# A change to a kernel

A Trainium2 kernel in raw Bass. Each change is traced through the code before it is run; then its result is given, and at the end why.

## The inputs

The reference program's inputs, by name, type and shape:

~~~text
L0_attn_x: float32 [8, 256, 128]
L0_attn_W_in: float32 [256, 128]
L0_attn_W_conv: float32 [128, 1, 4]
L0_attn_b_conv: float32 [128]
L0_attn_W_xproj: float32 [32, 128]
L0_attn_W_dt: float32 [128, 128]
L0_attn_b_dt: float32 [128]
L0_attn_A_log: float32 [128, 16]
L0_attn_ln_gamma: float32 [128]
L0_attn_ln_beta: float32 [128]
L0_attn_W_out: float32 [128, 128]
L0_attn_b_out: float32 [128]
L0_ffn_gate_w: float32 [8, 128]
L0_ffn_gate_up_w: float32 [8, 1024, 128]
L0_ffn_down_w: float32 [8, 128, 512]
~~~

## The kernel

This version passes the check below. Parts that the changes do not touch are left out, as marked.

~~~python
from contextlib import ExitStack
import concourse.bass as bass
from concourse import mybir
ALU = mybir.AluOpType
ACT = mybir.ActivationFunctionType
AX = mybir.AxisListType
F32 = mybir.dt.float32
F32R = mybir.dt.float32r
BF16 = mybir.dt.bfloat16
I32 = mybir.dt.int32
I16 = mybir.dt.int16
U32 = mybir.dt.uint32
P = 128
B, L, D = 8, 256, 128
T = B * L
C = T // P
GROUPS, GC = 4, C // 4
GT = GC * P
E, F, TOPK = 8, 512, 2
FC = F // P
J = TOPK * C
# ... lines 22 to 35 stand in the diff
TAPS = 4
PAD = TAPS
BLEN = L + PAD
# ... lines 39 to 46 left out
POOL_DELTA_AT, POOL_GATE_AT = 11, 12
Y_BANK = (0, 1, 7, 6)
# ... lines 49 to 62 stand in the diff
K_IDENT, K_CENTRE, K_GATE = 0, P, 2 * P
K_FIRST = K_GATE + E
K_TRI = K_FIRST + 8
K_IOTA = K_TRI + P // 2
K_TILES = K_IOTA + P * JQ // 2
K_BLOCK = K_TILES + NT * JQ // 2
K_TILE = K_BLOCK + J // 2
K_P = K_TILE + NT
K_SEL = K_P + 1
K_ORDER = K_SEL + 2 * N
K_COLS = K_ORDER + E
# ... lines 74 to 80 left out
def past(value):
    return not isinstance(value, int) or value > 0
# ... lines 83 to 91 left out
def within(t):
    return not isinstance(t, int) or t < NT
def macaron_block(nc, x_in, experts_in, consts_in, vectors_in, mats_in, out):
    with ExitStack() as ctx:
        def sb(name, shape, dt=F32):
            return ctx.enter_context(nc.sbuf_tensor(name, shape, dt))
        def sem(name):
            return ctx.enter_context(nc.semaphore(name))
        xn_dram = [nc.dram_tensor(f"xn_rows_{l}", (T, D), F32).ap() for l in range(2)]
        y_dram = [nc.dram_tensor(f"expert_rows_{l}", (TOPK * T, D), F32).ap() for l in range(2)]
        ps = ctx.enter_context(nc.psum_tensor("ps", [P, 8, 512], F32))
        consts = sb("consts", [P, K_COLS])
        vectors = sb("vectors", [P, V_COLS])
        mats = sb("mats", [P, M_COLS])
        ident = consts[:, K_IDENT:K_IDENT + P]
        tri_b = consts[:, K_TRI:K_IOTA].bitcast(BF16)
# ... lines 108 to 122 stand in the diff
        beta_b = sb("beta_b", [P, P])
        centred_gate = sb("centred_gate", [P, E])
        neg_a = sb("neg_a", [P, N])
        x = sb("x", [P, C, D])
        xn = sb("xn", [P, C, D])
        xnT = sb("xnT", [P, B, BLEN])
        stats = sb("stats", [P, C, 6])
        mv = sb("mv", [P, C, 2])
        var_e = sb("var_e", [P, C])
        rstd = sb("rstd", [P, C])
        yrstd = sb("yrstd", [P, C])
        var_y = sb("var_y", [P, C])
        shift = sb("shift", [P, C])
        neg_mean = sb("neg_mean", [P, C])
# ... lines 137 to 139 left out
        first = sb("first", [P, C])
# ... lines 141 to 153 left out
        slot = sb("slot", [P, C, E])
# ... lines 155 to 163 left out
        at_ids = at_tile + J * NT // 2
        in_row = shared[:, at_row:at_tile].bitcast(BF16).rearrange("p (a r j) -> p a r j", a=PAIRS, j=JQ)
        in_tile = shared[:, at_tile:at_ids].bitcast(BF16).rearrange("p (a t j) -> p a t j", a=PAIRS, t=NT)
        ids_rhs = shared[:, at_ids:at_ids + J * NT].bitcast(BF16).rearrange(
            "p (v a t j) -> p v a t j", v=2, a=PAIRS, t=NT)
        put_f = sb("put_f", [P, NT])
        put_i = sb("put_i", [P, NT], I32)
        get_i = sb("get_i", [P, NT], I32)
        le_end = sb("le_end", [P, NT, E])
# ... lines 173 to 183 stand in the diff
        ybuf = [rows.rearrange("p (c k d) -> p c k d", k=TOPK, c=GC) for rows in
                [ring_space[:, i * TOPK * GT:(i + 1) * TOPK * GT] for i in range(3)] + [gate[:, 0:TOPK * GT]]]
        delta = xn[:].rearrange("p c d -> p (c d)")
# ... lines 187 to 190 left out
        soft = hidden[:, 2, :]
        rings = ring_space[:, 0:6 * GT].rearrange("p (r t) -> p r t", r=6)
        out_scaled = shared[:, 0:4 * GT].rearrange("p (q t) -> p q t", q=GROUPS)
        bx, hs = [rings[:, 0], rings[:, 1], gelu[:, 0], gelu[:, 1]], rings[:, 2:6]
# ... lines 195 to 210 stand in the diff
        logits_ready, ldiff_ready, e2_ready = sem("logits_ready"), sem("ldiff_ready"), sem("e2_ready")
        half_w_ready = sem("half_w_ready")
        picked_ready, prefix_ready = sem("picked_ready"), sem("prefix_ready")
        onehot_ready, onehot_used = sem("onehot_ready"), sem("onehot_used")
        in_tile_ready, rows_ready = sem("in_tile_ready"), sem("rows_ready")
# ... lines 216 to 225 stand in the diff
        x_moved = sem("x_moved")
        conv_done, z_done, silu_done, gate_ready = sem("conv_done"), sem("z_done"), sem("silu_done"), sem("gate_ready")
# ... lines 228 to 243 left out
        def y_bank(q):
            if isinstance(q, int):
                return ps[:, 7 - q % 2, :]
            return ps[:, bass.ds(q + 5, 1), :].rearrange("p o t -> p (o t)")
        def next_bank(q):
            if isinstance(q, int):
                return ps[:, 7 - (q + 1) % 2, :]
            return ps[:, bass.ds(q * -1 + 8, 1), :].rearrange("p o t -> p (o t)")
        def group_cols(q):
            return slice(q * GT, (q + 1) * GT) if isinstance(q, int) else bass.ds(q * GT, GT)
# ... lines 254 to 263 stand in the diff
            else:
                engine.wait_ge(out_added, g - POOL_ADDS + 1)
        def add_output(engine, q, done):
            engine.wait_ge(out_scaled_s, q + 1)
            engine.tensor_tensor(x[:, grp(q), :].rearrange("p c d -> p (c d)"),
                                 x[:, grp(q), :].rearrange("p c d -> p (c d)"), out_scaled[:, q],
                                 ALU.add).then_inc(done, 1)
# ... lines 271 to 283 stand in the diff
                for g in range(GROUPS):
# ... lines 285 to 292 stand in the diff
                    sp.wait_ge(scattered[r], 16 * (l + 1) * PER_SLOT[r])
                for g in range(GROUPS):
                    sp.dma_start(ybuf[g], y_rows[:, grp(g)]).then_inc(y_loaded[g], 16)
            for g in range(GROUPS):
                sp.wait_ge(x_moved, GROUPS + g + 1)
                sp.dma_start(out[:, grp(g), :], x[:, grp(g), :]).then_inc(stored, 16)
            sp.wait_ge(stored, 16 * GROUPS)
        @block.gpsimd
        def _(pool):
# ... lines 302 to 311 left out
            def rsqrt(s, g, groups=1):
# ... lines 313 to 328 stand in the diff
                pool.tensor_tensor(yrstd[:, v], var_y[:, v], neg_half[:, v], ALU.pow).then_inc(yrstd_ready, 1)
            def ffn(l):
                t0 = l * NT
                def get(t):
                    r = t % RING
                    if t >= RING:
                        pool.wait_ge(x_turned, t0 + t - RING + 1)
                    pool.indirect_dma_start(
                        out=xg[:, r, :], out_offset=None, in_=xn_dram[l],
                        in_offset=bass.IndirectOffsetOnAxis(ap=get_i[:, t:t + 1].bitcast(U32), axis=0),
                        bounds_check=T - 1, oob_is_err=False).then_inc(gathered[r], 16)
                def put(t):
                    pool.wait_ge(y_ready, t0 + t + 1)
# ... lines 342 to 350 left out
                for t in range(RING, NT + PUT_AFTER):
                    if t < NT:
# ... lines 353 to 355 left out
            def mamba():
                rsqrt(1, 0)
                rsqrt(1, 1)
# ... lines 359 to 365 stand in the diff
                    pool.tensor_tensor(delta[:, group_cols(q)], delta[:, group_cols(q)], soft, ALU.add
                                       ).then_inc(delta_ready, 1)
                def gate_delta(q):
                    pool.tensor_tensor(gate[:, group_cols(q)], gate[:, group_cols(q)], delta[:, group_cols(q)], ALU.mult
# ... lines 370 to 380 left out
                def step(k, n, ring_new):
# ... lines 382 to 385 left out
                    pool.tensor_tensor(hc[:, n % 4, :], hs[:, n % 4, :], c_row[:, n % 4, :],
                                       ALU.mult).then_inc(hc_ready, 1)
# ... lines 388 to 391 left out
                with pool.Fori(1, GROUPS - 1) as q:
                    for n in range(N):
                        before(q, n)
                        step(q * N + n, n, False)
# ... lines 396 to 409 stand in the diff
            rsqrt_y(1)
# ... lines 411 to 414 left out
            for g in range(GROUPS):
                rsqrt(2, g)
                mean_shift(2, g)
            ffn(1)
        @block.scalar
        def _(act):
            def copy_turned(s, g):
                act.wait_ge(xn_turned, s * GROUPS + g + 1)
                nc.scalar.copy(batch_pair(g), ps[:, TURN_BANK + g % 2, :].rearrange("p (b t) -> p b t", b=2)
# ... lines 424 to 430 stand in the diff
                    i = nc.scalar.activation(xn[:, c, :], x[:, c, :], ACT.Identity, bias=shift[:, c:c + 1],
                                             scale=rstd[:, c:c + 1])
                i.then_inc(xn_ready, 1)
            def scale_output(q):
                act.wait_ge(yrstd_ready, q + 1)
                act.wait_ge(out_done, q + 1)
                for c in range(GC):
                    i = nc.scalar.activation(out_scaled[:, q, c * P:(c + 1) * P], ps[:, 2 + q, c * P:(c + 1) * P],
                                             ACT.Copy, scale=yrstd[:, q * GC + c:q * GC + c + 1])
                i.then_inc(out_scaled_s, 1)
            def scale_experts(l, g):
                act.wait_ge(y_loaded[g], 16 * (l + 1))
                act.wait_ge(half_w_ready, l + 1)
                for c in range(GC):
                    i = nc.scalar.activation(ybuf[g][:, c, 0, :], ybuf[g][:, c, 0, :], ACT.Copy,
                                             scale=half_w[:, 0, g * GC + c:g * GC + c + 1])
                i.then_inc(y_scaled, 1)
            def load_table(function, i):
                nc.scalar.activation(table_use[:, i:i + 1], consts[:, 0:1], function)
            def row_ids(l):
                act.wait_ge(in_tile_ready, l + 1)
                nc.scalar.activation(ids_rhs[:, 1], in_tile[:], ACT.Copy, scale=consts[:, K_P:K_P + 1]).then_inc(rows_ready, 1)
            def second_weight(l):
                act.wait_ge(ldiff_ready, l + 1)
# ... lines 455 to 489 stand in the diff
                    if q >= 2:
# ... lines 491 to 493 left out
                def bc_hi(q, bank):
                    nc.scalar.copy(bc[:, group_cols(q)], bank[0:BCR]).then_inc(bc_hi_done, 1)
                def dt_abs(q, bank):
                    nc.scalar.activation(soft, bank, ACT.Abs, bias=vectors[:, V_BDT:V_BDT + 1])
                def dt_positive(q, bank):
# ... lines 499 to 528 left out
                nc.scalar.copy(conv_w[:].rearrange("p a b -> p (a b)"), ps[:, SETUP_BANK[0], :]).then_inc(setup_copied, 1)
                act.wait_ge(setup_mm, 2)
                nc.scalar.copy(out_w[:], ps[:, SETUP_BANK[1], 0:P]).then_inc(setup_copied, 1)
# ... lines 532 to 558 left out
                def copy_c(k, n, first, ring_new):
# ... lines 560 to 564 left out
                    nc.scalar.copy(c_row[:, n % 4, :], ps[:, 2 + n % 2, :]).then_inc(c_copied, 1)
# ... lines 566 to 580 left out
                for n in range(N):
# ... lines 582 to 612 stand in the diff
            nc.scalar.activation(neg_a[:], vectors[:, V_ALOG:V_ALOG + N], ACT.Exp).then_inc(act_order, 1)
# ... lines 614 to 634 left out
        def _(pe):
            def keep_clock(n, bank=SPARE_BANK):
                for _ in range(n):
                    pe.matmul(ps[:, bank, :], ones_b[:], spread(ones_b[:], 1, [P, F // P, P]), start=True, stop=True)
            def turn_group(s, g):
# ... lines 640 to 647 left out
                rows = xn if s == 1 else x
# ... lines 649 to 666 stand in the diff
            def logits(l, g):
                pe.wait_ge(xnT_ready, 2 * l * GROUPS + g + 1)
                for c in range(GC):
                    at = 2 * g + c // 2, PAD + (c % 2) * P
                    m = pe.matmul(ps[:, LOGITS_BANK, (g * GC + c) * E:(g * GC + c + 1) * E],
                                  xnT[:, at[0], at[1]:at[1] + P], centred_gate[:], start=True, stop=True)
# ... lines 673 to 689 left out
            def setup():
                pe.wait_ge(consts_ready, 1)
                for k in range(TAPS):
                    m = pe.transpose(ps[:, SETUP_BANK[0], k * P:(k + 1) * P], conv_rows[:, k, :], ident)
                m.then_inc(setup_mm, 1)
                pe.matmul(ps[:, SETUP_BANK[1], 0:P], consts[:, K_CENTRE:K_CENTRE + P], out_g[:],
                          start=True, stop=True).then_inc(setup_mm, 1)
                pe.matmul(ps[:, SETUP_BANK[2], 0:P], beta_b[:], mats[:, M_OUT:M_OUT + D],
                          start=True, stop=True).then_inc(setup_mm, 1)
            def ffn(l):
                t0 = l * NT
# ... lines 701 to 738 stand in the diff
                    pe.reg_load(weights_reg[slot % UNROLL], weights_i[0:1, bass.ds(t, 1)])
                def weights_at(slot, width):
                    return pe.snap(weights_reg[slot % UNROLL], min_val=0, max_val=E - 1) * width
                if l:
                    keep_clock(6)
                pe.wait_ge(index_ready, l + 1)
                keep_clock(8 if l else 4, GATE_BANK[1])
# ... lines 746 to 772 stand in the diff
                def convolve(q):
# ... lines 774 to 811 left out
                def spread_b(q, n, first=False):
                    if not first:
                        pe.wait_ge(bx_ready, q * N + n - 1)
                    pe.matmul(ps[:, n % 2, :], sel_r[0:BCR, n:n + 1].to_broadcast([BCR, P]),
                              bc[0:BCR, bass.ds(q * GT, GT)], start=True, stop=True).then_inc(b_spread, 1)
                def spread_c(q, n, first=False):
                    if not first:
                        pe.wait_ge(c_copied, q * N + n - 1)
                    pe.matmul(ps[:, 2 + n % 2, :], sel_r[0:BCR, N + n:N + n + 1].to_broadcast([BCR, P]),
                              bc[0:BCR, bass.ds(q * GT, GT)], start=True, stop=True).then_inc(c_spread, 1)
# ... lines 822 to 903 left out
            keep_clock(12, START_BANK)
            pe.wait_ge(consts_in_s, 16)
            centre_gate()
            for g in range(GROUPS + 1):
# ... lines 908 to 910 left out
                    pe.wait_ge(centred_copied, 1)
# ... lines 912 to 924 stand in the diff
            keep_clock(10)
# ... lines 926 to 928 left out
        def _(dve):
# ... lines 930 to 934 left out
            def statistics(rows, g, ready_sem, var=var_e, negate=False):
# ... lines 936 to 943 left out
                dve.tensor_scalar(var[:, grp(g)], mv[:, grp(g), 1], EPS, None, ALU.add).then_inc(ready_sem, 1)
            def input_statistics(g, negate=False):
                statistics(lambda c: x[:, g * GC + c, :], g, var_ready, negate=negate)
            def normalise(s, g):
                dve.wait_ge(rstd_ready, s * GROUPS + g + 1)
                if s:
                    dve.wait_ge(xn_stored[g], 16)
                for c in range(g * GC, (g + 1) * GC):
                    i = dve.tensor_scalar(xn[:, c, :], x[:, c, :], mv[:, c, 0:1], rstd[:, c:c + 1],
                                          ALU.subtract, ALU.mult)
                i.then_inc(xn_ready, 1)
            def route(l):
                shape = [P, C, E]
                rows = ps[:, LOGITS_BANK, 0:C * E].rearrange("p (c e) -> p c e", e=E)
                def take(rows, k):
                    chain(dve.tensor_reduce(best[:, k], rows, AX.X, ALU.max))
                    chain(dve.tensor_tensor(at_best[:], rows, spread(best[:, k], 2, shape), ALU.is_equal))
                    chain(dve.tensor_tensor(place[:], at_best[:], spread(consts[:, K_ORDER:K_ORDER + E], 1, shape), ALU.mult))
                    chain(dve.tensor_reduce(first[:], place[:], AX.X, ALU.min))
                    chain(dve.tensor_tensor(top[:, k], place[:], spread(first[:], 2, shape), ALU.is_equal))
                dve.wait_ge(logits_ready, (l + 1) * GROUPS)
                take(rows, 0)
                chain(dve.scalar_tensor_tensor(out=second_lg[:], in0=top[:, 0], scalar=FAR, in1=rows,
                                               op0=ALU.mult, op1=ALU.add))
# ... lines 968 to 976 stand in the diff
                with nc.allow_low_precision(reason="whole numbers up to 5000"):
                    chain(dve.tensor_scalar(ntile[:], counts, float(P - 1), None, ALU.add))
                chain(dve.tensor_scalar(ntile[:], ntile[:], -P, None, ALU.bitwise_and))
                chain(dve.tensor_tensor_scan(tile_end[:], ones_f[:], ntile[:], 0.0, ALU.mult, ALU.add))
                chain(dve.tensor_tensor(base[:], tile_end[:], ntile[:], ALU.subtract))
                chain(dve.tensor_tensor(slot[:], spread(base[:], 1, [P, C, E]),
                                        ps[:, 3, 0:C * E].rearrange("p (c e) -> p c e", e=E), ALU.add))
                chain(dve.tensor_tensor(prod[:], top[:], spread(slot[:], 1, [P, TOPK, C, E]), ALU.mult))
# ... lines 985 to 997 left out
                dve.wait_ge(rstd_ready, (2 * l + 1) * GROUPS)
                dve.tensor_tensor(ldiff[:], ldiff_raw[:], rstd[:], ALU.mult).then_inc(ldiff_ready, 1)
# ... lines 1000 to 1002 left out
                chain(dve.tensor_scalar(put_f[:], ps[:, 4, NT:2 * NT], float(J), float(J * P), ALU.mult, ALU.add))
                chain(dve.tensor_tensor(put_i[:], put_f[:], ps[:, 4, 0:NT], ALU.add))
                dve.tensor_scalar(get_i[:], put_i[:], 1, T - 1, ALU.logical_shift_right, ALU.bitwise_and).then_inc(index_ready, 1)
                chain(dve.tensor_reduce(exp_f[:], le_end[:], AX.X, ALU.add))
                dve.tensor_scalar(weights_i[:], exp_f[:], float(E - 1), None, ALU.min).then_inc(experts_ready, 1)
            def second_weights(l):
                dve.wait_ge(e2_ready, l + 1)
                chain(dve.tensor_scalar(den[:], e2[:], 1.0, None, ALU.add))
                chain(dve.reciprocal(den[:], den[:]))
# ... lines 1012 to 1021 stand in the diff
                for k in range(TAPS):
                    dve.tensor_scalar(conv_rows[:, k, :], mats[:, M_INX:M_INX + D], vectors[:, V_CONV + k:V_CONV + k + 1],
                                      None, ALU.mult)
                dve.tensor_scalar(out_g[:], mats[:, M_OUT:M_OUT + D], vectors[:, V_GAMMA:V_GAMMA + 1], None, ALU.mult)
                dve.tensor_copy(beta_b[:], vectors[:, V_BETA:V_BETA + 1].to_broadcast([P, P])).then_inc(consts_ready, 1)
                dve.wait_ge(setup_mm, 3)
                dve.tensor_tensor(out_c[:], ps[:, SETUP_BANK[2], 0:P], mats[:, M_BOUT:M_BOUT + D], ALU.add
# ... lines 1029 to 1048 stand in the diff
                    if past(l * PER_SLOT[r] + n):
# ... lines 1050 to 1064 stand in the diff
            def add_experts(l, g):
                dve.wait_ge(y_loaded[g], 16 * (l + 1))
                for c in range(GC):
                    at = g * GC + c
                    i = dve.scalar_tensor_tensor(out=x[:, at, :], in0=ybuf[g][:, c, 1, :], scalar=half_w[:, 1, at:at + 1],
                                                 in1=x[:, at, :], op0=ALU.mult, op1=ALU.add)
# ... lines 1071 to 1073 left out
                dve.tensor_tensor(x[:, grp(g), :], x[:, grp(g), :], ybuf[g][:, :, 0, :], ALU.add).then_inc(x_moved, 1)
                dve.wait_ge(x_moved, l * GROUPS + g + 1)
            def mamba():
                def gate_product(q):
                    dve.wait_ge(silu_done, q + 1)
                    dve.wait_ge(z_done, q + 1)
                    dve.tensor_tensor(gate[:, q * GT:(q + 1) * GT], ps[:, Z_BANK + q % 2, :], silu[:, q % 2, :],
                                      ALU.mult).then_inc(gate_ready, 1)
                def bc_lo(q, bank):
                    dve.wait_ge(bc_hi_done, q + 1)
                    part = bc[0:2 * N, group_cols(q)]
                    dve.tensor_tensor(part, bank[0:2 * N], part.bitcast(F32), ALU.subtract).then_inc(bc_ready, 1)
# ... lines 1086 to 1103 left out
                dve.tensor_tensor(gate[:, 0:GT], gate[:, 0:GT], delta[:, 0:GT], ALU.mult).then_inc(dg_ready, 1)
                for bank in range(2):
                    gate_product(2 + bank)
                    dve.wait_ge(gate_ready, 3 + bank)
                    dve.memset(ps[:, DECAY_BANK + bank, 0:GT:L], 0.0).then_inc(decay_padded, 1)
                def y_add(q, bank=None):
                    dve.wait_ge(hc_summed, (q + 1) * N)
                    at = xnT[:, bass.ds(q * 2, 2), PAD:BLEN]
                    dve.tensor_tensor(at, (y_bank(q) if bank is None else bank).rearrange("p (b t) -> p b t", b=2), at,
                                      ALU.add).then_inc(yT_ready, 1)
                def b_times_input(q, n, ring_new=False):
# ... lines 1115 to 1117 left out
                    dve.tensor_tensor(bx[n % 4], ps[:, n % 2, :], gate[:, bass.ds(q * GT, GT)],
                                      ALU.mult).then_inc(bx_ready, 1)
                def scan(q, n, first):
# ... lines 1121 to 1125 left out
                    dve.tensor_tensor_scan(hs[:, n % 4, :], ps[:, DECAY_BANK + n % 2, :], bx[n % 4], 0.0,
                                           ALU.mult, ALU.add).then_inc(h_ready, 1)
# ... lines 1128 to 1166 left out
                input_statistics(0, True)
                add_output(dve, 2, out_added)
                add_output(dve, 3, out_added)
                wait_output_added(dve, 1)
                input_statistics(1, True)
# ... lines 1172 to 1187 stand in the diff
            setup()
            mamba()
# ... lines 1190 to 1194 left out
_INS = ["x_rows", "experts", "consts", "vectors", "mats"]
# ... lines 1196 to 1239 left out
~~~

## The check

Each version is built for the chip and then run in the instruction-level simulator with its race detector on. The run must end, and the outputs must be finite and agree with the reference within bounds. A version can fail by a data race, a semaphore race, a deadlock, NaN or inf, wrong values, a read of memory that it has not written, or a refusal by the build. The simulator fills memory that was never written with NaN and refuses most reads of bytes that still belong to an earlier tile.

## Change 1, to the kernel above

~~~diff
--- before.py
+++ after.py
@@ -22,14 +22,14 @@
 NT = (T * TOPK - E) // P + E
 RING = 6
 UNROLL = 6
-HEAD, TAIL = 7, 2
+HEAD, TAIL = 6, 3
 LOOPS = (NT - TAIL - HEAD) // UNROLL
-TURN_AHEAD, TURN_H_AFTER, DOWN_AFTER = 2, 1, 2
-assert TURN_AHEAD == 2 and TURN_AHEAD <= TAIL and DOWN_AFTER <= HEAD
+TURN_AHEAD, DOWN_AFTER = 2, 2
+X_SLOTS, W_SLOTS, H_SLOTS = 3, 3, 3
+assert TURN_AHEAD == 2 and TURN_AHEAD < TAIL and DOWN_AFTER <= HEAD
 PUT_AFTER = RING + TURN_AHEAD + DOWN_AFTER
 PER_SLOT = tuple(len(range(r, NT, RING)) for r in range(RING))
 HALVES = slice(0, F // 2), slice(F // 2, F)
-GATE_AND_UP = slice(0, F), slice(F, 2 * F)
 GU = 2 * F
 WCOLS = GU + FC * D
 N = 16
@@ -49,14 +49,12 @@
 TURN_BANK = 0
 LOGITS_BANK = 2
 CENTRED_BANK = 6
-BY_PE, BY_DVE = (1, 2, 3, 4), (0, 5, 6, 7)
+WITH_ROWS = 6
 FAR = -3e38
 START_BANK = 7
-ACT_GROUPS = 1, 0, GROUPS
 POOL_ADDS = 2
-X_BANK, GATE_BANK, UP_BANK, HT_BANK, RESULT_BANK = 0, (1, 3), (2, 6), 7, (4, 5)
+X_BANK, GATE_BANK, UP_BANK, RESULT_BANK = (0, 7), (1, 3), (2, 6), (4, 5)
 SETUP_BANK = 3, 1, 7
-SPLIT_BANK = (5, 6), (7, 1)
 SPARE_BANK = 1
 B_LAG, C_LAG = 5, 4
 JQ = 2
@@ -108,15 +106,15 @@
         ones_b = sb("ones_b", [P, P], BF16)
         sel_r = sb("sel_r", [P, 2 * N], F32R)
         ones_f = sb("ones_f", [P, E])
-        w_hi = sb("w_hi", [P, E, GU], F32R)
-        w_lo = sb("w_lo", [P, E, GU], F32R)
+        w_gate_up = sb("w_gate_up", [P, E, GU])
+        w_now = sb("w_now", [P, W_SLOTS, GU])
         w_down = sb("w_down", [P, E, FC * D])
-        minus_ident = sb("minus_ident", [P, P], F32R)
         ring_space = sb("ring_space", [P, 6 * GT])
         neg_half = sb("neg_half", [P, C])
         table_use = sb("table_use", [P, 4])
         conv_rows = sb("conv_rows", [P, TAPS, P])
         conv_w = sb("conv_w", [P, TAPS, P])
+        flat_gate_up = w_gate_up[:].rearrange("p e w -> p (e w)")
         out_g = sb("out_g", [P, P])
         out_w = sb("out_w", [P, P])
         out_c = sb("out_c", [P, P])
@@ -173,11 +171,9 @@
         exp_f = sb("exp_f", [P, NT])
         weights_i = sb("weights_i", [P, NT], I32)
         xg = sb("xg", [P, RING, D])
-        xT_hi = sb("xT_hi", [P, 3, P], F32R)
-        xT_lo = sb("xT_lo", [P, 3, P], F32R)
-        hidden = sb("hidden", [P, 4, F])
-        gelu, hact = hidden[:, 0:2], hidden[:, 2:4]
-        hT = sb("hT", [P, 3, F])
+        xT = sb("xT", [P, X_SLOTS, P])
+        hidden = sb("hidden", [P, 2 + H_SLOTS, F])
+        gelu, hact = hidden[:, 0:2], hidden[:, 2:2 + H_SLOTS]
         ysb = sb("ysb", [P, RING, D])
         ids = sb("ids", [P, NT])
         gate = sb("gate", [P, T])
@@ -195,16 +191,13 @@
         consts_in_s, vectors_in_s, mats_in_s = sem("consts_loaded"), sem("vectors_loaded"), sem("mats_loaded")
         consts_rest_s = sem("consts_rest_loaded")
         x_loaded = [sem(f"x_loaded_{g}") for g in range(GROUPS)]
-        w_loaded, down_loaded = [sem(f"w_loaded_{e}") for e in range(E)], sem("down_loaded")
-        w_hi_done, w_rest_made, w_lo_done = sem("w_hi_done"), sem("w_rest_made"), sem("w_lo_done")
-        w_lo_by_dve = sem("w_lo_by_dve")
-        minus_ident_ready = sem("minus_ident_ready")
+        w_loaded, down_loaded = sem("w_loaded"), sem("down_loaded")
         dve_order, act_order, pool_order = sem("dve_order"), sem("act_order"), sem("pool_order")
         consts_ready = sem("consts_ready")
         setup_mm, setup_copied = sem("setup_mm"), sem("setup_copied")
         xnT_padded = sem("xnT_padded")
         var_ready, rstd_ready, shift_ready = sem("var_ready"), sem("rstd_ready"), sem("shift_ready")
-        xn_ready, xn_last_ready = sem("xn_ready"), sem("xn_last_ready")
+        xn_ready = sem("xn_ready")
         xn_turned, xnT_ready = sem("xn_turned"), sem("xnT_ready")
         xn_stored = [sem(f"xn_stored_{g}") for g in range(GROUPS)]
         gate_centred, centred_copied = sem("gate_centred"), sem("centred_copied")
@@ -216,10 +209,10 @@
         index_ready, experts_ready = sem("index_ready"), sem("experts_ready")
         gathered = [sem(f"gathered_{r}") for r in range(RING)]
         scattered = [sem(f"scattered_{r}") for r in range(RING)]
-        x_turned, xT_hi_done, xT_ready = sem("x_turned"), sem("xT_hi_done"), sem("xT_ready")
+        x_turned, xT_ready = sem("x_turned"), sem("xT_ready")
+        w_gate_ready, w_up_ready = sem("w_gate_ready"), sem("w_up_ready")
         gate_done, gelu_done = sem("gate_done"), sem("gelu_done")
         up_done, hact_done = sem("up_done"), sem("hact_done")
-        h_turned, hT_ready = sem("h_turned"), sem("hT_ready")
         down_done, y_ready = sem("down_done"), sem("y_ready")
         y_loaded = [sem(f"y_loaded_{g}") for g in range(GROUPS)]
         y_scaled, second_added = sem("y_scaled"), sem("second_added")
@@ -254,10 +247,7 @@
         def grp(g):
             return slice(g * GC, (g + 1) * GC)
         def wait_normalised(engine, s, g):
-            if s == 0 and g >= ACT_GROUPS[0]:
-                engine.wait_ge(xn_last_ready, g - ACT_GROUPS[0] + 1)
-            else:
-                engine.wait_ge(xn_ready, (0, ACT_GROUPS[0], ACT_GROUPS[0] + GROUPS)[s] + g + 1)
+            engine.wait_ge(xn_ready, s * GROUPS + g + 1)
         def wait_output_added(engine, g):
             if g < POOL_ADDS:
                 engine.wait_ge(out_added_pool, g + 1)
@@ -271,13 +261,16 @@
         block = ctx.enter_context(nc.Block())
         @block.sync
         def _(sp):
+            sp.dma_start(consts[:, 0:K_FIRST], consts_in[:, 0:K_FIRST]).then_inc(consts_in_s, 16)
             for g in range(GROUPS):
                 sp.dma_start(x[:, grp(g), :], x_in[:, grp(g), :]).then_inc(x_loaded[g], 16)
-                if g == 0:
-                    sp.dma_start(consts[:, 0:K_FIRST], consts_in[:, 0:K_FIRST]).then_inc(consts_in_s, 16)
             sp.dma_start(consts[:, K_FIRST:K_COLS], consts_in[:, K_FIRST:K_COLS]).then_inc(consts_rest_s, 16)
-            for e in range(E):
-                sp.dma_start(w_lo[:, e, :].bitcast(F32), experts_in[:, e, 0:GU]).then_inc(w_loaded[e], 16)
+            def load_expert(e):
+                sp.dma_start(w_gate_up[:, e, :], experts_in[:, e, 0:GU]).then_inc(w_loaded, 16)
+            def load_down(experts):
+                sp.dma_start(w_down[:, experts, :], experts_in[:, experts, GU:WCOLS]).then_inc(down_loaded, 16)
+            for e in range(WITH_ROWS):
+                load_expert(e)
             for l in range(2):
                 rows = xn_dram[l].rearrange("(p c) d -> p c d", p=P)
                 y_rows = y_dram[l].rearrange("(p c k) d -> p c k d", k=TOPK, p=P)
@@ -285,8 +278,11 @@
                     wait_normalised(sp, 2 * l, g)
                     sp.dma_start(rows[:, grp(g), :], xn[:, grp(g), :]).then_inc(xn_stored[g], 16)
                 if l == 0:
+                    for e in range(WITH_ROWS, E):
+                        load_expert(e)
+                    load_down(slice(0, E // 2))
                     sp.wait_ge(gathered[0], 16)
-                    sp.dma_start(w_down[:], experts_in[:, :, GU:WCOLS]).then_inc(down_loaded, 16)
+                    load_down(slice(E // 2, E))
                     sp.dma_start(mats[:], mats_in).then_inc(mats_in_s, 16)
                     sp.dma_start(vectors[:], vectors_in).then_inc(vectors_in_s, 16)
                 for r in range(RING):
@@ -313,16 +309,10 @@
                 v = slice(g * GC, (g + groups) * GC)
                 pool.wait_ge(var_ready, s * GROUPS + g + groups)
                 pool.tensor_tensor(rstd[:, v], var_e[:, v], neg_half[:, v], ALU.pow).then_inc(rstd_ready, groups)
-            def mean_shift(s, g):
-                pool.wait_ge(rstd_ready, s * GROUPS + g + 1)
-                pool.tensor_tensor(shift[:, grp(g)], neg_mean[:, grp(g)], rstd[:, grp(g)], ALU.mult
-                                   ).then_inc(shift_ready, 1)
-            def normalise(s, g):
-                pool.wait_ge(rstd_ready, s * GROUPS + g + 1)
-                for c in range(g * GC, (g + 1) * GC):
-                    i = pool.tensor_scalar(xn[:, c, :], x[:, c, :], mv[:, c, 0:1], rstd[:, c:c + 1],
-                                           ALU.subtract, ALU.mult)
-                i.then_inc(xn_last_ready, 1)
+            def mean_shift(s, g, groups=1):
+                v = slice(g * GC, (g + groups) * GC)
+                pool.wait_ge(rstd_ready, s * GROUPS + g + groups)
+                pool.tensor_tensor(shift[:, v], neg_mean[:, v], rstd[:, v], ALU.mult).then_inc(shift_ready, groups)
             def rsqrt_y(g):
                 v = grp(g)
                 pool.wait_ge(yvar_ready, g + 1)
@@ -359,7 +349,7 @@
                 rsqrt(1, 2)
                 rsqrt(1, 3)
                 pool.wait_ge(setup_copied, 3)
-                pool.wait_ge(xn_ready, ACT_GROUPS[0] + GROUPS)
+                pool.wait_ge(xn_ready, 2 * GROUPS)
                 pool.tensor_tensor(x[:], x[:], spread(out_c[:], 1, [P, C, D]), ALU.add).then_inc(cb_added, 1)
                 pool.wait_ge(cb_added, 1)
                 def add_delta(q):
@@ -396,14 +386,9 @@
                         prepare(q, n)
                 for n in range(N):
                     step((GROUPS - 1) * N + n, n, False)
-            pool.wait_ge(consts_in_s, 16)
-            pool.tensor_scalar(minus_ident[:], ident, -1.0, None, ALU.mult).then_inc(minus_ident_ready, 1)
-            rsqrt(0, 0, 2)
-            mean_shift(0, 0)
-            normalise(0, 1)
-            rsqrt(0, 2, 2)
-            normalise(0, 2)
-            normalise(0, 3)
+            for g in range(0, GROUPS, 2):
+                rsqrt(0, g, 2)
+                mean_shift(0, g, 2)
             ffn(0)
             mamba()
             rsqrt_y(0)
@@ -424,7 +409,7 @@
                                ).then_inc(xnT_ready, 1)
             order = [0]
             def normalise(s, g):
-                act.wait_ge(shift_ready, (ACT_GROUPS[0] if s else 0) + g + 1)
+                act.wait_ge(shift_ready, (GROUPS if s else 0) + g + 1)
                 if s:
                     act.wait_ge(xn_stored[g], 16)
                 for c in range(g * GC, (g + 1) * GC):
@@ -455,35 +440,42 @@
                 nc.scalar.activation(e2[:], ldiff[:], ACT.Exp).then_inc(e2_ready, 1)
             def ffn(l):
                 t0 = l * NT
-                def x_hi(t, slot):
+                def x_copy(t, slot):
                     act.wait_ge(x_turned, t0 + t + 1)
-                    if past(t0 + t - 2):
-                        act.wait_ge(up_done, t0 + t - 2)
-                    nc.scalar.copy(xT_hi[:, slot % 3, :], ps[:, X_BANK, 0:P]).then_inc(xT_hi_done, 1)
+                    if past(t0 + t - X_SLOTS + 1):
+                        act.wait_ge(up_done, t0 + t - X_SLOTS + 1)
+                    nc.scalar.copy(xT[:, slot % X_SLOTS, :], ps[:, X_BANK[slot % 2], 0:P]).then_inc(xT_ready, 1)
+                def read_expert(t, slot):
+                    act.reg_load(act_expert[slot % UNROLL], weights_i[0:1, bass.ds(t, 1)])
+                def gate_weights(t, slot):
+                    at = act.snap(act_expert[slot % UNROLL], min_val=0, max_val=E - 1) * GU
+                    if past(t0 + t - W_SLOTS + 1):
+                        act.wait_ge(gate_done, 2 * (t0 + t - W_SLOTS + 1))
+                    act.wait_ge(w_loaded, 16 * E)
+                    nc.scalar.copy(w_now[:, slot % W_SLOTS, 0:F], flat_gate_up[:, bass.ds(at, F)]).then_inc(w_gate_ready, 1)
                 def act_gelu(t, slot):
-                    act.wait_ge(gate_done, t0 + t + 1)
                     if past(t0 + t - 1):
                         act.wait_ge(hact_done, 2 * (t0 + t - 1))
-                    for half in HALVES:
+                    for i, half in enumerate(HALVES):
+                        act.wait_ge(gate_done, 2 * (t0 + t) + i + 1)
                         nc.scalar.activation(gelu[:, slot % 2, half], ps[:, GATE_BANK[slot % 2], half], ACT.Gelu
                                              ).then_inc(gelu_done, 1)
-                def hT_copy(t, slot):
-                    act.wait_ge(h_turned, t0 + t + 1)
-                    if past(t0 + t - 2):
-                        act.wait_ge(down_done, t0 + t - 2)
-                    nc.scalar.copy(hT[:, slot % 3, :], ps[:, HT_BANK, :]).then_inc(hT_ready, 1)
                 def step(i, slot, rounds):
+                    if within(i + TURN_AHEAD + 1):
+                        read_expert(i + TURN_AHEAD + 1, slot + TURN_AHEAD + 1)
                     act_gelu(i, slot)
-                    if past(i - TURN_H_AFTER + 1):
-                        hT_copy(i - TURN_H_AFTER, slot - TURN_H_AFTER)
                     if within(i + TURN_AHEAD):
-                        x_hi(i + TURN_AHEAD, slot + TURN_AHEAD)
-                x_hi(0, 0)
+                        x_copy(i + TURN_AHEAD, slot + TURN_AHEAD)
+                        gate_weights(i + TURN_AHEAD, slot + TURN_AHEAD)
+                act.wait_ge(experts_ready, l + 1)
+                for t in range(TURN_AHEAD + 1):
+                    read_expert(t, t)
+                for t in range(TURN_AHEAD):
+                    gate_weights(t, t)
                 load_table(ACT.Gelu, 2 + l)
-                x_hi(1, 1)
+                for t in range(TURN_AHEAD):
+                    x_copy(t, t)
                 tile_steps(act, step)
-                for t in range(NT - TURN_H_AFTER, NT):
-                    hT_copy(t, t % UNROLL)
             def mamba():
                 def input_silu(q):
                     act.wait_ge(conv_done, q + 1)
@@ -582,31 +574,14 @@
                     copy_c((GROUPS - 1) * N + n, n, False, False)
                     if n + 1 < N:
                         decay(GROUPS - 1, n + 1)
-            def hi_part(e):
-                act.wait_ge(w_loaded[e], 16)
-                nc.scalar.copy(w_hi[:, e, :], w_lo[:, e, :].bitcast(F32)).then_inc(w_hi_done, 1)
-            def lo_part(e):
-                for i, half in enumerate(GATE_AND_UP):
-                    act.wait_ge(w_rest_made, 2 * BY_PE.index(e) + i + 1)
-                    nc.scalar.copy(w_lo[:, e, half], ps[:, SPLIT_BANK[BY_PE.index(e) % 2][i], :]).then_inc(w_lo_done, 1)
+            act_expert = [act.alloc_register(f"act_expert_{r}") for r in range(UNROLL)]
             act.wait_ge(gate_centred, 1)
             nc.scalar.copy(centred_gate[:], ps[:, CENTRED_BANK, 0:E]).then_inc(centred_copied, 1)
             for g in range(GROUPS):
                 copy_turned(0, g)
-            hi_part(0)
-            hi_part(1)
-            hi_part(2)
-            normalise(0, 0)
-            hi_part(3)
-            lo_part(1)
-            hi_part(4)
+            for g in range(GROUPS):
+                normalise(0, g)
             row_ids(0)
-            hi_part(5)
-            hi_part(6)
-            lo_part(2)
-            hi_part(7)
-            lo_part(3)
-            lo_part(4)
             ffn(0)
             second_weight(0)
             act.wait_ge(vectors_in_s, 16)
@@ -649,18 +624,7 @@
                 for c in range(GC):
                     t = pe.transpose(ps[:, TURN_BANK + g % 2, c * P:(c + 1) * P], rows[:, g * GC + c, :], ident)
                 t.then_inc(xn_turned, 1)
-            flat_hi, flat_lo, flat_down = (w[:].rearrange("p e w -> p (e w)") for w in (w_hi, w_lo, w_down))
-            def split_weights(e):
-                pe.wait_ge(w_hi_done, e + 1)
-                k = BY_PE.index(e)
-                if k == 0:
-                    pe.wait_ge(minus_ident_ready, 1)
-                for i, half in enumerate(GATE_AND_UP):
-                    if k >= 2:
-                        pe.wait_ge(w_lo_done, 2 * (k - 2) + i + 1)
-                    pe.matmul(ps[:, SPLIT_BANK[k % 2][i], :], ident, w_lo[:, e, half].bitcast(F32), start=True, stop=False)
-                    pe.matmul(ps[:, SPLIT_BANK[k % 2][i], :], minus_ident[:], w_hi[:, e, half],
-                              start=False, stop=True).then_inc(w_rest_made, 1)
+            flat_down = w_down[:].rearrange("p e w -> p (e w)")
             def centre_gate():
                 pe.matmul(ps[:, CENTRED_BANK, 0:E], consts[:, K_CENTRE:K_CENTRE + P], consts[:, K_GATE:K_GATE + E],
                           start=True, stop=True).then_inc(gate_centred, 1)
@@ -701,38 +665,35 @@
                 def turn_x(t, slot, n):
                     r = slot % RING
                     pe.wait_ge(gathered[r], (l * PER_SLOT[r] + n + 1) * 16)
-                    if past(t0 + t):
-                        pe.wait_ge(xT_ready, t0 + t)
-                    pe.transpose(ps[:, X_BANK, 0:P], xg[:, r, :], ident).then_inc(x_turned, 1)
-                def split_product(acc, slot, expert, first):
-                    hi, lo = (w[:, bass.ds(expert + first, F)] for w in (flat_hi, flat_lo))
-                    pe.matmul(acc, xT_hi[:, slot % 3, :], hi, start=True, stop=False)
-                    pe.matmul(acc, xT_hi[:, slot % 3, :], lo, start=False, stop=False)
-                    return pe.matmul(acc, xT_lo[:, slot % 3, :], hi, start=False, stop=True)
+                    if past(t0 + t - 1):
+                        pe.wait_ge(xT_ready, t0 + t - 1)
+                    pe.transpose(ps[:, X_BANK[slot % 2], 0:P], xg[:, r, :], ident).then_inc(x_turned, 1)
+                def through_w(bank, slot, first, done):
+                    for f in range(FC):
+                        m = pe.matmul(ps[:, bank, f * P:(f + 1) * P],
+                                      w_now[:, slot % W_SLOTS, first + f * P:first + (f + 1) * P],
+                                      xT[:, slot % X_SLOTS, :], start=True, stop=True)
+                        if f in done:
+                            m.then_inc(done[f], 1)
                 def gate(t, slot):
                     pe.wait_ge(xT_ready, t0 + t + 1)
+                    pe.wait_ge(w_gate_ready, t0 + t + 1)
                     if past(t0 + t - 1):
                         pe.wait_ge(gelu_done, 2 * (t0 + t - 1))
-                    split_product(ps[:, GATE_BANK[slot % 2], :], slot, weights_at(slot, GU), 0).then_inc(gate_done, 1)
+                    through_w(GATE_BANK[slot % 2], slot, 0, {FC // 2 - 1: gate_done, FC - 1: gate_done})
                 def up(t, slot):
+                    pe.wait_ge(w_up_ready, t0 + t + 1)
                     if past(t0 + t - 1):
                         pe.wait_ge(hact_done, 2 * (t0 + t - 1))
-                    split_product(ps[:, UP_BANK[slot % 2], :], slot, weights_at(slot, GU), F).then_inc(up_done, 1)
-                def turn_h(t, slot):
-                    if past(t0 + t):
-                        pe.wait_ge(hT_ready, t0 + t)
+                    through_w(UP_BANK[slot % 2], slot, F, {FC - 1: up_done})
+                def down(t, slot):
+                    expert = weights_at(slot, FC * D)
+                    if past(t0 + t - 1):
+                        pe.wait_ge(y_ready, t0 + t - 1)
                     for f in range(FC):
                         if f % 2 == 0:
                             pe.wait_ge(hact_done, 2 * (t0 + t) + f // 2 + 1)
-                        m = pe.transpose(ps[:, HT_BANK, f * P:(f + 1) * P], hact[:, slot % 2, f * P:(f + 1) * P], ident)
-                    m.then_inc(h_turned, 1)
-                def down(t, slot):
-                    expert = weights_at(slot, FC * D)
-                    pe.wait_ge(hT_ready, t0 + t + 1)
-                    if past(t0 + t - 1):
-                        pe.wait_ge(y_ready, t0 + t - 1)
-                    for f in range(FC):
-                        m = pe.matmul(ps[:, RESULT_BANK[slot % 2], 0:D], hT[:, slot % 3, f * P:(f + 1) * P],
+                        m = pe.matmul(ps[:, RESULT_BANK[slot % 2], 0:D], hact[:, slot % H_SLOTS, f * P:(f + 1) * P],
                                       flat_down[:, bass.ds(expert + f * D, D)], start=(f == 0), stop=(f == FC - 1))
                     m.then_inc(down_done, 1)
                 def read_expert(t, slot):
@@ -746,27 +707,20 @@
                 pe.wait_ge(experts_ready, l + 1)
                 read_expert(0, 0)
                 turn_x(0, 0, 0)
-                pe.wait_ge(w_lo_done, 2 * len(BY_PE))
-                pe.wait_ge(w_lo_by_dve, 2 + len(BY_DVE[1:]))
                 def step(i, slot, rounds):
                     if within(i + 1):
                         read_expert(i + 1, slot + 1)
                     gate(i, slot)
                     if isinstance(i, int) and i == 0:
                         turn_x(1, 1, 0)
-                        pe.wait_ge(w_lo_by_dve, 2 * len(BY_DVE))
                     up(i, slot)
-                    if past(i - TURN_H_AFTER + 1):
-                        turn_h(i - TURN_H_AFTER, slot - TURN_H_AFTER)
                     if within(i + TURN_AHEAD):
                         turn_x(i + TURN_AHEAD, slot + TURN_AHEAD, rounds(TURN_AHEAD))
                     if isinstance(i, int) and i == DOWN_AFTER:
-                        pe.wait_ge(down_loaded, 16)
+                        pe.wait_ge(down_loaded, 32)
                     if past(i - DOWN_AFTER + 1):
                         down(i - DOWN_AFTER, slot - DOWN_AFTER)
                 tile_steps(pe, step)
-                for t in range(NT - TURN_H_AFTER, NT):
-                    turn_h(t, t % UNROLL)
                 for t in range(NT - DOWN_AFTER, NT):
                     down(t, t % UNROLL)
             def mamba():
@@ -912,13 +866,11 @@
                 if g:
                     logits(0, g - 1)
             keep_clock(4, START_BANK)
-            split_weights(1)
             pe.wait_ge(consts_rest_s, 16)
+            keep_clock(6, START_BANK)
             prefix(0)
-            split_weights(2)
-            split_weights(3)
+            keep_clock(10)
             onehot(0)
-            split_weights(4)
             ffn(0)
             mamba()
             prefix(1)
@@ -968,9 +920,7 @@
                 take(second_lg[:], 1)
                 dve.tensor_tensor(picked[:, 0:C, :], top[:, 0], top[:, 1], ALU.add).then_inc(picked_ready, 1)
                 dve.tensor_tensor(ldiff_raw[:], best[:, 1], best[:, 0], ALU.subtract)
-                if l == 0:
-                    lo_part(0, slice(0, GU), 2)
-                else:
+                if l:
                     input_statistics(3, True)
                 dve.wait_ge(prefix_ready, l + 1)
                 counts = ps[:, 3, C * E:(C + 1) * E]
@@ -1012,10 +962,6 @@
                 dve.tensor_scalar(half_w[:, 0], den[:], 0.5, None, ALU.mult)
                 chain(dve.tensor_tensor(half_w[:, 1], den[:], e2[:], ALU.mult))
                 dve.tensor_scalar(half_w[:, 1], half_w[:, 1], 0.5, None, ALU.mult).then_inc(half_w_ready, 1)
-            def lo_part(e, part, halves=1):
-                dve.wait_ge(w_hi_done, e + 1)
-                dve.tensor_tensor(w_lo[:, e, part], w_lo[:, e, part].bitcast(F32), w_hi[:, e, part].bitcast(F32),
-                                  ALU.subtract).then_inc(w_lo_by_dve, halves)
             def setup():
                 dve.wait_ge(mats_in_s, 16)
                 dve.wait_ge(vectors_in_s, 16)
@@ -1029,20 +975,22 @@
                                   ).then_inc(setup_copied, 1)
             def ffn(l):
                 t0 = l * NT
-                def x_lo(t, slot):
-                    dve.wait_ge(xT_hi_done, t0 + t + 1)
-                    if past(t0 + t - 2):
-                        dve.wait_ge(up_done, t0 + t - 2)
-                    dve.tensor_tensor(xT_lo[:, slot % 3, :], ps[:, X_BANK, 0:P], xT_hi[:, slot % 3, :].bitcast(F32),
-                                      ALU.subtract).then_inc(xT_ready, 1)
+                def read_expert(t, slot):
+                    dve.reg_load(dve_expert[slot % UNROLL], weights_i[0:1, bass.ds(t, 1)])
+                def up_weights(t, slot):
+                    at = dve.snap(dve_expert[slot % UNROLL], min_val=0, max_val=E - 1) * GU
+                    if past(t0 + t - W_SLOTS + 1):
+                        dve.wait_ge(up_done, t0 + t - W_SLOTS + 1)
+                    dve.wait_ge(w_loaded, 16 * E)
+                    dve.tensor_copy(w_now[:, slot % W_SLOTS, F:GU], flat_gate_up[:, bass.ds(at + F, F)]).then_inc(w_up_ready, 1)
                 def h_act(t, slot):
                     dve.wait_ge(up_done, t0 + t + 1)
-                    if past(t0 + t - 1):
-                        dve.wait_ge(h_turned, t0 + t - 1)
+                    if past(t0 + t - H_SLOTS + 1):
+                        dve.wait_ge(down_done, t0 + t - H_SLOTS + 1)
                     for i, half in enumerate(HALVES):
                         dve.wait_ge(gelu_done, 2 * (t0 + t) + i + 1)
-                        dve.tensor_tensor(hact[:, slot % 2, half], ps[:, UP_BANK[slot % 2], half], gelu[:, slot % 2, half],
-                                          ALU.mult).then_inc(hact_done, 1)
+                        dve.tensor_tensor(hact[:, slot % H_SLOTS, half], ps[:, UP_BANK[slot % 2], half],
+                                          gelu[:, slot % 2, half], ALU.mult).then_inc(hact_done, 1)
                 def y_copy(t, slot, n):
                     r = slot % RING
                     dve.wait_ge(down_done, t0 + t + 1)
@@ -1050,15 +998,18 @@
                         dve.wait_ge(scattered[r], (l * PER_SLOT[r] + n) * 16)
                     dve.tensor_copy(ysb[:, r, :], ps[:, RESULT_BANK[slot % 2], 0:D]).then_inc(y_ready, 1)
                 def step(i, slot, rounds):
+                    if within(i + TURN_AHEAD + 1):
+                        read_expert(i + TURN_AHEAD + 1, slot + TURN_AHEAD + 1)
                     h_act(i, slot)
-                    if within(i + TURN_AHEAD):
-                        x_lo(i + TURN_AHEAD, slot + TURN_AHEAD)
                     if past(i - DOWN_AFTER + 1):
                         y_copy(i - DOWN_AFTER, slot - DOWN_AFTER, rounds(-DOWN_AFTER))
-                x_lo(0, 0)
-                if l == 0:
-                    lo_part(BY_DVE[-1], GATE_AND_UP[1])
-                x_lo(1, 1)
+                    if within(i + TURN_AHEAD):
+                        up_weights(i + TURN_AHEAD, slot + TURN_AHEAD)
+                dve.wait_ge(experts_ready, l + 1)
+                for t in range(TURN_AHEAD + 1):
+                    read_expert(t, t)
+                for t in range(TURN_AHEAD):
+                    up_weights(t, t)
                 tile_steps(dve, step)
                 for t in range(NT - DOWN_AFTER, NT):
                     y_copy(t, t % UNROLL, t // RING)
@@ -1172,16 +1123,13 @@
                 wait_output_added(dve, 2)
                 input_statistics(2, True)
                 wait_output_added(dve, 3)
+            dve_expert = [dve.alloc_register(f"dve_expert_{r}") for r in range(UNROLL)]
             for g in range(GROUPS):
                 dve.wait_ge(x_loaded[g], 16)
-                input_statistics(g, g < ACT_GROUPS[0])
+                input_statistics(g, True)
             dve.wait_ge(consts_rest_s, 16)
             dve.wait_ge(xnT_padded, 1)
             route(0)
-            for half in GATE_AND_UP:
-                for e in BY_DVE[1:]:
-                    if (e, half) != (BY_DVE[-1], GATE_AND_UP[1]):
-                        lo_part(e, half)
             ffn(0)
             second_weights(0)
             dve.tensor_copy(sel_r[:], consts[:, K_SEL:K_SEL + 2 * N])
~~~

### Trace

Step 1. The hunks in order:
- Constants: HEAD 7→6, TAIL 2→3, X/W/H_SLOTS=3, X_BANK=(0,7); HT_BANK and the split banks go.
- SBUF: `w_hi`, `w_lo`, `minus_ident`, `xT_hi`, `xT_lo` and `hT` go. `w_gate_up`, `w_now` and `xT` come. `hidden` has 5 slots.
- Semaphores: one `w_loaded`, plus `w_gate_ready` and `w_up_ready`. `xn_last_ready`, the split semaphores, `h_turned` and `hT_ready` go.
- SP: consts load first, experts in two batches, `w_down` in two DMAs.
- Pool: `mean_shift` takes groups; Pool no longer normalises.
- ACT: normalises all of s=0, copies x and gate weights, and runs gelu per half on a finer `gate_done`.
- PE: `through_w` makes the hidden layer already transposed; `turn_h` goes.
- DVE: `up_weights`, three hact slots, and negated statistics for every group.

Step 2. Space. Removed per partition: 32768+32768+512+1536+1536+6144 = 75264 bytes. Added: 32768+12288+1536+2048 = 48640 bytes. SBUF use falls.

Step 3. Loop bounds. NT = 4088//128 + 8 = 39 and LOOPS = 30/6 = 5. If the omitted `tile_steps` follows HEAD and TAIL, the looped i runs 6..35. There `read_expert(i+3)` reaches column 38, the last of `weights_i`. Static i=36 has `within(39)` false. Closed by TAIL=3.

Step 4. Do the normalisation counts agree? Pool raises `shift_ready` by 2 twice, giving 4 for s=0; `mean_shift(2,g)` then gives 5..8, matching ACT's `(GROUPS if s else 0)+g+1`. `xn_ready` gets 4 from ACT, 4 from DVE (s=1) and 4 from ACT (s=2), matching `s*GROUPS+g+1` and Pool's 8. `input_statistics(g, True)` requests `neg_mean` for every group; the lines writing it are left out. Counts agree.

Step 5. Could the shared DMA semaphores be met early? `w_loaded` is waited only at 16*E=128, the total of eight DMAs. `down_loaded` is waited only at 32, the total of two. Neither can be met by a partial set, so completion order does not matter.

Step 6. Expert registers. ACT and DVE both wait `experts_ready, l+1` before loading t=0,1,2. Step i loads i+3, and the weight copy uses i+2, loaded one step earlier. Six registers hold these apart. Both register lists are allocated before `ffn(0)` is called. Offset e*GU, plus F for up, addresses expert e's row correctly.

Step 7. Layout of the product. `through_w` has lhsT = w[D,128 features] and rhs = xT[D,128 tokens], so the output chunk f is [features,tokens]. `down` uses that chunk as lhsT against `flat_down` [features,D], giving [tokens,D]. This replaces `turn_h` exactly. All operands are plain fp32 in SBUF and outputs are fp32 PSUM. Each chunk has one `start=True, stop=True` matmul; clearing the written bits of its neighbours loses no data, since nothing accumulates there.

Step 8. Slot reuse, t=3: `x_copy(3)` waits up_done≥1, so up(0) has read xT slot 0. `gate_weights(3)` waits gate_done≥2, both halves of tile 0. `up_weights(3)` waits up_done≥1. `h_act(3)` waits down_done≥1, so hact slot 0 is free. At layer 1, t0=39 is divisible by 3, so the threefold slots continue. The twofold banks do not: tiles 38 and 39 both take slot 0. PE passed `xT_ready` 39 in gate(38) and `hact_done` 78 in down(38), which covers X and GATE bank 0 before they are reused.

Step 9. Can the new waits form a cycle? First trips: PE turns x0; ACT copies weights 0 and 1, then x0; PE runs gate(0), then turns x1; ACT copies x1. Meanwhile DVE has supplied up weights 0 and 1, so up(0) runs. At i=10, PE's gate(10) needs x and gate weights from ACT step 8, up(10) needs DVE step 8, and down(8) needs hact(8). DVE h_act(10) needs down(7), from PE step 9. At i=38 no ahead work remains, and down(37), down(38) follow. No cycle appears.

Step 10. Bank reuse at the start of ffn. Bank 1 held turned rows; ACT's copies were observed through `xnT_ready` before the logits. Bank 2 held logits and bank 3 the prefix; DVE finished both before `experts_ready`. At layer 0, bank 7 held only PE's clock matmuls before x1. At layer 0, bank 6 is guarded by `centred_copied`. Closed for layer 0.

Step 11. Is a gate bank held by one engine at a time? The old code read it after the whole product:
`act.wait_ge(gate_done, t0 + t + 1)`.
Now PE signals `{FC // 2 - 1: gate_done, FC - 1: gate_done}`, at f=1 and f=3, and ACT waits `2 * (t0 + t) + i + 1`. For t=0, f=0 and f=1 fill columns 0..255 of bank 1 and `gate_done` becomes 1. PE then issues f=2 into columns 256..383 with no wait at all. ACT, once its prologue has finished, passes the wait for 1 and reads `ps[:, 1, 0:256]`.

Step 12. Do disjoint columns excuse this? The bytes differ, but each bank is 2 KiB = 512 fp32 per partition, so both halves are bank 1 across all four quadrants. The Trainium skill's PSUM page states that a TensorE write and a ScalarE read of one bank and quadrant at once raise a collision, disjoint columns included, and that guarding must be by bank rather than by address.

Step 13. Does another line delay ACT? For t=0 ACT's prologue ends with `x_copy(1)`, whose turn PE issues after all four gate matmuls, so the first tile is probably covered by x_turned. This corrects step 11's example. For t=1: x_copy(2) waits for `turn_x(2)`, issued in PE step 0 before gate(1); gate_weights(2) needs no gate result. ACT then reaches act_gelu(1), and `past(0)` is false, so only gate_done≥3 stands before the read of bank 3. PE raises 3 after f=1 and writes f=2 and f=3 to the same bank. Nothing orders that read against those writes. The same holds at t=10 (bank 1, threshold 21) and t=38 (threshold 77). The `gelu_done` wait in `gate` protects only the next use of the bank.

Step 14. Other bank pairs. `up_done` comes only at f=3, so DVE reads a finished up bank. Result banks 4 and 5 are read after `down_done`. X banks are read after the transpose. Only the gate half-signal breaks the pattern. In `soft = hidden[:, 2, :]`, mamba reuses hact slot 0 far later; its writer `dt_abs` takes a PSUM bank, but its waits are left out.

Step 15. Weighing. Buffers, counts and layout appear sound. The one fault is ACT reading half 0 of a gate bank while PE still writes half 1, first open at tile 1 and repeating through both layers. Given a check that counts bank conflicts, the forecast is a race in PSUM. The remaining doubt is whether the detector judges by bank or only by bytes.

Verdict before the run: it fails with a data race (chance of passing: 30 in 100).

### Result

The version failed with a data race.

~~~text
PsumBankConflict: PSUM bank conflict (core 0): Activation READ(ps) and the earlier PE WRITE(ps) both use PSUM bank 3, partitions 0-31, and nothing orders them: the earlier instruction is PE instruction #133 and engine Activation is only synchronized with PE instructions through #131.
Prior Instruction I-2533 :  PE Matmult out=[dt.float32@ps_set+1920:[[4096, 128], [1, 128]]] in=[dt.float32@xT_set+128:[[384, 128], [1, 128]], dt.float32@w_now_set+1408:[[3072, 128], [1, 128]]] start_tensor_calc=True stop_tensor_calc=True tile_size=(128, 128) tile_position=(0, 0)  update:S[gate_done]++1
Current Instruction I-1131 : ACT Activation wait:S[gate_done]>=3 out=[dt.float32@hidden_set+512:[[2560, 128], [1, 256]]] in=[dt.float32@ps_set+1536:[[4096, 128], [1, 256]], 0, 1, 0] func=ActivationFunctionType.Gelu  update:S[gelu_done]++1
~~~

## Trying a fix

Step 13 found this: ACT's read at `ps_set+1536` waits only for `gate_done` 3, while PE's f=3 matmul #133 at +1920 writes bank 3 and PE is synchronized through #131. The repair must hold both Gelu halves until that tile's second signal; no other printed bank is read half-finished.

~~~diff
--- before.py
+++ after.py
@@ -457,6 +457,6 @@
                     if past(t0 + t - 1):
                         act.wait_ge(hact_done, 2 * (t0 + t - 1))
-                    for i, half in enumerate(HALVES):
-                        act.wait_ge(gate_done, 2 * (t0 + t) + i + 1)
+                    act.wait_ge(gate_done, 2 * (t0 + t + 1))
+                    for half in HALVES:
                         nc.scalar.activation(gelu[:, slot % 2, half], ps[:, GATE_BANK[slot % 2], half], ACT.Gelu
                                              ).then_inc(gelu_done, 1)
~~~

The threshold becomes 4 at tile 1, raised by the f=3 matmul, so both reads follow all four writes to the bank. PE needs no Gelu result of the same tile to reach that signal, and totals stay at two per tile, so no cycle or miscount is added. What remains is a second fault in left-out lines, such as a Mamba alias or a bank handover, that the early stop hid; a pass is more likely. Chance of passing: 80 in 100.

The patched version passed the check.

The pass confirms that holding both Gelu reads for the full bank clears this conflict and that no other fault shows under this check; the patched version was not run on a chip. The patch cures the fault and gives up the overlap of the first Gelu half with f=2 and f=3. In the cause, "PE is synchronized through #131" misreads the message: it is ACT that is synchronized with PE through #131. The f=1 increment now releases no wait of its own, but it still counts: every wait on `gate_done`, the one in `gate_weights` included, expects two per tile. The call in `gate` could drop it if those thresholds were halved with it.

## Why change 1 failed

The rule is in the Trainium skill's PSUM page and in the message: a TensorE write and a ScalarE read must not meet in one bank and quadrant, disjoint columns included. Before the change, `split_product` raised `gate_done` only on its last matmul into the bank, and ACT waited `t0 + t + 1` before both halves. A chip would be harmed whenever the two overlap in time: the page gives a collision error and mostly wrong data for the reader.

The trace in hindsight. The forecast was right. Step 13 decided it: it placed the first open read at tile 1, bank 3, threshold 3, and steps 11 and 12 supplied the early signal and the bank rule. Step 11's tile 0 example is no race, as step 13 already says. The result settles step 15's doubt: the checker judges by bank, since the two byte ranges do not overlap. The patched version also supports the closures of steps 2 to 10 under this check. Step 3 assumed the omitted `tile_steps`, step 4 rested on unprinted `neg_mean` lines, and step 14 left `dt_abs` open because its waits are left out.

To carry over. When a change signals part of a matmul result early so that another engine can start, check whether the remaining matmuls write the same PSUM bank and quadrant. Disjoint columns do not make the early read safe.
